# A change to a kernel

A Trainium2 kernel in raw Bass. Each change is traced through the code before it is run; then its result is given, and at the end why.

## The inputs

From the reference program:

~~~python
kernel_name = 'mk_adaln_attn_ffn_d1_seqx_r8_3f3c92'
~~~

The reference program's inputs, by name, type and shape:

~~~text
x: float32 [8, 128, 512]
itok_B_3_7: int32 [8]
itok_B_0_2: int32 [8]
L0_cond_weight: float32 [8, 512, 512]
L0_attn_Wq: float32 [512, 512]
L0_attn_Wk: float32 [512, 128]
L0_attn_Wv: float32 [512, 128]
L0_attn_Wo: float32 [512, 512]
L0_attn_cos: float32 [512, 16]
L0_attn_sin: float32 [512, 16]
L0_cond2_W: float32 [512, 512]
L0_cond2_lora_A: float32 [5, 512, 32]
L0_cond2_lora_B_w: float32 [512, 32]
L0_ffn_W_base: float32 [512, 512]
L0_ffn_b_base: float32 [512]
L0_ffn_W_router: float32 [8, 512]
L0_ffn_A: float32 [8, 16, 512]
L0_ffn_B: float32 [8, 512, 16]
~~~

## The kernel

This version passes the check below. Parts that the changes do not touch are left out, as marked.

~~~python
from contextlib import ExitStack
import concourse.bass as bass
from concourse import mybir
ALU = mybir.AluOpType
ACT = mybir.ActivationFunctionType
AX_X = mybir.AxisListType.X
AX_XY = mybir.AxisListType.XY
F32 = mybir.dt.float32
F32R = mybir.dt.float32r
U32 = mybir.dt.uint32
I32 = mybir.dt.int32
BF16 = mybir.dt.bfloat16
P = 128
MASKED = -3.0e38
def build_program(nc, x, x_t, cond_ids, lora_ids, cond_w_t, w_q, w_kv, w_o, cos, sin, w2, lora_a, lora_b,
                  base_t, base_bias, router_t, experts_a_t, experts_b, out):
    BATCH, T, D = x.shape
    assert T == P
    KT = D // P
    HD = cos.shape[1]
    KV = w_kv.shape[1] // 2
    GROUPS = KV // HD
    PER = D // KV
    HEADS = GROUPS * PER
    PAIRS = GROUPS // 2
    TILE = 2 * HD
    assert KV == P and TILE == 32 and PAIRS == 4 and PER == 4
    EXPERTS = router_t.shape[1]
    RANK = experts_a_t.shape[1] // EXPERTS
    LR = lora_a.shape[2]
    GATES = EXPERTS + EXPERTS * RANK
    NCOND, NLORA = cond_w_t.shape[0], lora_a.shape[0]
    QK = D + KV
    QKV = D + 2 * KV
    FFN = GATES + D
    HALF = FFN // 2
    LEFT = D - HALF
    SCORE_SCALE = float(HD) ** -0.5
    LORA_SCALE = 16 / 32
    MOE_SCALE = 32 / 16
    with ExitStack() as ctx:
        def sb(name, shape, dt=F32):
            return ctx.enter_context(nc.sbuf_tensor(name, shape, dt))
        def sem(name):
            return ctx.enter_context(nc.semaphore(name))
        assert P // LR == 4
        LOW_X, LOW_B, LOW_A = 1, 2, 3
        class Pair:
            def __init__(self, hi, lo):
                self.hi, self.lo = hi, lo
        def pair(name, shape):
            return Pair(sb(name + "_hi", shape, F32R), sb(name + "_lo", shape, F32R))
        bank = [ctx.enter_context(nc.psum_tensor(f"bank{i}", [P, 512], F32)) for i in range(8)]
        s_ps = bank[0:4]
        c_ps, d_ps, x_ps, y_ps = bank[4:8]
        SIDE = slice(D - P, D)
# ... lines 57 to 64 left out
        shared = sb("shared", [P, 2 * KT * FFN], F32R)
        def part(at, size):
            return shared[:, at:at + KT * size].rearrange("p (k n) -> p k n", k=KT)
        ffn_w = Pair(part(0, FFN), part(KT * FFN, FFN))
# ... lines 69 to 80 left out
        low_ts = lambda r: low_t_last if r == LAST else low_t
# ... lines 82 to 166 left out
        q_done, kv_done, rope_q, rope_k, qk_ready, v_ready = (sem("q_done"), sem("kv_done"), sem("rope_q"),
                                                              sem("rope_k"), sem("qk_ready"), sem("v_ready"))
# ... lines 169 to 175 left out
        x1t_done, x1t_hi, x1t_lo = sem("x1t_done"), sem("x1t_hi"), sem("x1t_lo")
        low_done, low_hi, low_rested, low_lo = sem("low_done"), sem("low_hi"), sem("low_rested"), sem("low_lo")
# ... lines 178 to 181 left out
        FUSED = 2 * (KT + 1)
# ... lines 183 to 194 left out
        LAST = BATCH - 1
        ROUNDS = range(1, LAST - 1)
        batch = lambda b: 0 <= b < BATCH
# ... lines 198 to 201 left out
            def load_condition(g):
                n = sp.value_load(ids[0:1, g:g + 1], min_val=0, max_val=NCOND - 1)
                if g == 1:
                    sp.wait_ge(cond_lo_first, KT)
                else:
                    sp.wait_ge(cond_lo, KT * (g - 1))
                sp.wait_ge(xt_lo, g)
                sp.dma_start(cond_raw[:, :, :],
                             cond_w_t[bass.ds(n, 1), :, :].rearrange("a (k p) o -> p (a k) o", p=P)
                             ).then_inc(cond_in, 16)
                sp.dma_start(xt_raw[:, :, :], x_t[g:g + 1, :, :].rearrange("a (k p) s -> p (a k) s", p=P)
                             ).then_inc(xt_in, 16)
            def load_batch(b):
                n = sp.value_load(ids[0:1, b + BATCH:b + BATCH + 1], min_val=0, max_val=NLORA - 1)
                if b > 0:
                    sp.wait_ge(a_lo, b)
                sp.dma_start(a_raw[:, :, :], lora_a[bass.ds(n, 1), :, :].rearrange("a (k p) r -> p (a k) r", p=P)
                             ).then_inc(a_in, 16)
                if b > 0:
                    sp.wait_ge(x1_ready, b)
                sp.dma_start(x_nat[:, :], x[b:b + 1, :, :].rearrange("a s d -> s (a d)")).then_inc(x_in, 16)
            def store(q):
                sp.wait_ge(out_ready, q + 1)
                sp.dma_start(out[q:q + 1, :, :].rearrange("a s d -> s (a d)"), out_sb[:, :]).then_inc(out_free, 16)
# ... lines 226 to 250 left out
            def later_weights():
                sp.dma_start(bias_row[:, :], base_bias.partition_broadcast(P)).then_inc(bias_in, 16)
                sp.dma_start(stage_c[:, :], experts_b).then_inc(b_in, 16)
                sp.wait_ge(w2_lo, KT)
                sp.dma_start(stage_b[:, :].rearrange("p (k n) -> p k n", k=KT),
                             w_o.rearrange("(k p) n -> p k n", p=P)).then_inc(o_in, 16)
# ... lines 257 to 280 left out
        def _(pool):
# ... lines 282 to 303 left out
            def split_xt(g):
                pool.wait_ge(xt_hi, g + 1)
                pool.tensor_tensor(xt.lo[:, :, :], xt_raw[:, :, :], f32(xt.hi[:, :, :]), ALU.subtract
                                   ).then_inc(xt_lo, 1)
            def split_condition(g, k):
                pool.wait_ge(cond_hi, KT * g + k + 1)
                pool.tensor_tensor(cond_w.lo[:, k, :], cond_raw[:, k, :], f32(cond_w.hi[:, k, :]), ALU.subtract
                                   ).then_inc(cond_lo, 1)
            def split_output():
                for k in range(KT):
                    pool.wait_ge(o_hi, k + 1)
                    pool.tensor_tensor(o_w.lo[:, k, :], stage_b[:, k * D:(k + 1) * D], f32(o_w.hi[:, k, :]),
                                       ALU.subtract).then_inc(o_lo, 1)
            def split_experts():
                pool.wait_ge(b_hi, 1)
                pool.tensor_tensor(moe_b.lo, stage_c[:, :], f32(moe_b.hi), ALU.subtract).then_inc(b_lo, 1)
            def split_a(b):
                pool.wait_ge(a_hi, b + 1)
                pool.tensor_tensor(lora_aws(b)[:, :, LOW_A, :], a_raw[:, :, :], f32(lora_aws(b)[:, :, 0, :]), ALU.subtract
                                   ).then_inc(a_lo, 1)
            def add_rotated(f, multiplied, at, w):
                pool.wait_ge(multiplied, f + 1)
                pool.tensor_tensor(qk[:, at:at + w], rope_a[:, at:at + w], rope_b[:, at:at + w], ALU.add
                                   ).then_inc(qk_ready, 1)
            def add_bias(r):
                if r == 0:
                    pool.wait_ge(bias_in, 16)
                pool.wait_ge(x1_ready, r + 1)
                if 0 < r < LAST:
                    pool.wait_ge(out_ready, r)
                pool.tensor_tensor(x1_biases(r), x1[:, :], bias_row[:, :], ALU.add).then_inc(x1b_ready, 1)
            tables()
            split_xt(0)
            for f in range(2):
                split_condition(f + 1, 0)
                split_condition(f + 1, 1)
                add_rotated(f, rope_k, D, KV)
                add_rotated(f, rope_q, 0, D)
                split_condition(f + 1, 2)
                split_condition(f + 1, 3)
                split_xt(f + 1)
            for t in ROUNDS:
# ... lines 346 to 352 left out
                if batch(f):
                    add_rotated(f, rope_k, D, KV)
                    add_rotated(f, rope_q, 0, D)
                if prep:
# ... lines 357 to 361 left out
            split_a(LAST - 2)
            add_rotated(LAST, rope_k, D, KV)
            add_rotated(LAST, rope_q, 0, D)
            add_bias(LAST - 2)
# ... lines 366 to 369 left out
        def _(act):
            def copy(out, in_, scale=1.0):
                return nc.scalar.activation(out, in_, ACT.Copy, scale=scale)
            def split_xt(g):
                act.wait_ge(xt_in, 16 * (g + 1))
                copy(flat(xt.hi), flat(xt_raw)).then_inc(xt_hi, 1)
            def split_condition(g, ks):
                for k in ks:
                    if g == 0:
                        act.wait_ge(cond_first_in[k], 16)
                    else:
                        act.wait_ge(cond_in, 16 * g)
                    copy(cond_w.hi[:, k, :], cond_raw[:, k, :]).then_inc(cond_hi, 1)
            def split_qkv(k):
                act.wait_ge(qkv_in[k], 32)
                copy(qkv_w.hi[:, k, :], stage_a[:, k * QKV:(k + 1) * QKV]).then_inc(qkv_hi, 1)
            def split_rank():
                act.wait_ge(lb_in, 16)
                copy(lora_bw.hi[:, :, :, :], four_times(lora_b_raw)).then_inc(lb_hi, 1)
            def split_second(k):
                act.wait_ge(w2_in[k], 16)
                copy(w2_w.hi[:, k, :], stage_b[:, k * D:(k + 1) * D]).then_inc(w2_hi, 1)
            def split_ffn(k):
                act.wait_ge(ffn_in, 32)
                act.wait_ge(base_in[k], 16)
                copy(ffn_w.hi[:, k, :], stage_d[:, k * FFN:(k + 1) * FFN]).then_inc(ffn_hi, 1)
            def split_fused(n):
                act.wait_ge(fused, n + 1)
                to = lora_g[:, fused_cols[n % 2]] if n < 2 else fused_w.hi[:, n // 2 - 1, fused_cols[n % 2]]
                copy(to, fused_ps(n)).then_inc(fused_hi, 1)
            def split_output():
                act.wait_ge(o_in, 16)
                act.wait_ge(fused, FUSED)
                for k in range(KT):
                    copy(o_w.hi[:, k, :], stage_b[:, k * D:(k + 1) * D]).then_inc(o_hi, 1)
                act.wait_ge(b_in, 16)
                copy(moe_b.hi, stage_c[:, :]).then_inc(b_hi, 1)
            def split_a(b):
                act.wait_ge(a_in, 16 * (b + 1))
                copy(lora_aws(b)[:, :, 0:LOW_A, :], a_raw[:, :, :].unsqueeze(2).broadcast_to([P, KT, LOW_A, LR])
                     ).then_inc(a_hi, 1)
            def exp_top(q):
                act.wait_ge(gating, 6 * q + 4)
                nc.scalar.activation(top_exp[:, :], top_less[:, :], ACT.Exp).then_inc(top_exped, 1)
            def copy_c(f):
                act.wait_ge(c_done, f + 1)
                copy(turn[:, :], y_ps[:, :]).then_inc(c_copied, 1)
            def split_hidden(q):
                act.wait_ge(ht_done, q + 1)
                copy(hidden_t.hi, hidden_ps(q)[:, SIDE]).then_inc(ht_hi, 1)
            def split_c(f):
                act.wait_ge(ct_done, f + 1)
                copy(flat(c_t.hi), y_ps[:, :]).then_inc(ct_hi, 1)
            def spread_maxima(t):
                if t > 0:
                    act.wait_ge(scored_t, 8 * t)
                act.wait_ge(max_t, t + 1)
                for p in range(PER):
                    last = copy(max_rows[:, p, :], max_ps(t)[:, SIDE], own_p[:, p:p + 1])
                last.then_inc(max_spread, 1)
            def split_context(r):
                act.wait_ge(ctx_normed, r + 1)
                copy(flat(ctx_t.hi), ctx_n[:, :]).then_inc(ctx_hi, 1)
            def copy_v(f):
                act.wait_ge(kv_done, f + 1)
                if f == 0:
                    act.wait_ge(zeroed, 9)
                v = d_ps[:, KV:2 * KV].rearrange("s (j e d) -> s j e d", e=2, d=HD)
                for e in range(2):
                    copy(v_ones[f % 2][e][:, :, 0, :], v[:, :, e, :]).then_inc(v_ready, 1)
            def split_qk(f):
                act.wait_ge(qkt_done, f + 1)
                if f == 0:
                    act.wait_ge(owns_made, 3)
                for e in range(2):
                    copy(k_pad[f % 2].hi[:, e, :], d_ps[:, SIDE], own_e[:, e:e + 1]).then_inc(k_hi, 1)
                copy(flat(q_t[f % 2].hi), y_ps[:, :], SCORE_SCALE).then_inc(q_hi, 1)
            def exp_scores(t, e):
                if t == 0:
                    act.wait_ge((qkv_lo, ffn_lo)[e], KT)
                if t > 0:
                    act.wait_ge(ctx_done, 2 * t - 1 + e)
                for j in range(PAIRS):
                    act.wait_ge(scored_t, 8 * t + PAIRS * e + j + 1)
                    nc.scalar.activation(probs_t[e][j], s_ps[j][:, :], ACT.Exp).then_inc(exped, 1)
            def split_x1(r):
                act.wait_ge(x1t_done, r + 1)
                copy(flat(x1_ts(r).hi), attn_ps(r)[:, :]).then_inc(x1t_hi, 1)
            def split_low(r):
                act.wait_ge(low_done, r + 1)
                copy(low_ts(r), d_ps[:, 0:P], LORA_SCALE).then_inc(low_hi, 1)
            split_rank()
            split_xt(0)
            for k in range(KT):
                split_ffn(k)
            split_condition(0, range(KT))
            split_fused(0)
            split_second(0)
            split_second(1)
            copy_c(0)
            split_second(2)
            split_second(3)
            split_fused(1)
            split_c(0)
            split_qkv(0)
            split_qkv(1)
            split_fused(2)
            split_qkv(2)
            split_fused(3)
            split_qkv(3)
            split_fused(4)
            split_condition(1, range(2))
            copy_v(0)
            split_condition(1, range(2, KT))
            split_fused(5)
            split_xt(1)
            split_fused(6)
            split_qk(0)
            split_fused(7)
            copy_c(1)
            split_c(1)
            split_condition(2, range(KT))
            split_xt(2)
            copy_v(1)
            spread_maxima(0)
            exp_scores(0, 0)
            split_qk(1)
            split_fused(8)
            exp_scores(0, 1)
            split_fused(9)
            split_a(0)
            split_output()
            for t in ROUNDS:
                f, r, q, g = t + 1, t - 1, t - 2, t + 2
                prep = batch(f) and batch(g)
                if batch(q):
                    exp_top(q)
                if batch(f):
                    copy_c(f)
                if batch(q):
                    split_hidden(q)
                if batch(f):
                    split_c(f)
                if prep:
                    split_condition(g, range(KT))
                    split_xt(g)
                if batch(f):
                    copy_v(f)
                if batch(t):
                    spread_maxima(t)
                if batch(r):
                    split_context(r)
                if batch(t):
                    exp_scores(t, 0)
                if batch(f):
                    split_qk(f)
                if batch(r):
                    split_x1(r)
                if batch(t):
                    exp_scores(t, 1)
                if batch(r):
                    split_low(r)
                if batch(t):
                    split_a(t)
            b, c, d = LAST - 2, LAST - 1, LAST
            exp_top(b - 1)
            copy_c(d)
            split_hidden(b - 1)
            split_c(d)
            copy_v(d)
            spread_maxima(c)
            split_context(b)
            exp_scores(c, 0)
            split_qk(d)
            exp_scores(c, 1)
            split_x1(b)
            split_low(b)
            split_a(c)
            exp_top(b)
            spread_maxima(d)
            exp_scores(d, 0)
            split_context(c)
            exp_scores(d, 1)
            split_hidden(b)
            split_a(d)
            split_x1(c)
            split_context(d)
            split_low(c)
            split_x1(d)
            split_low(d)
            exp_top(c)
            split_hidden(c)
            exp_top(d)
            split_hidden(d)
        @block.vector
        def _(dve):
            def low_of(lo, value, hi):
                return nc.vector.tensor_tensor(lo, value, f32(hi), ALU.subtract)
            def owns():
                dve.wait_ge(tables_made, 1)
                nc.vector.tensor_reduce(own_e[:, :], ident[:, :].rearrange("r (j e d) -> r e j d", e=2, d=HD), AX_XY,
                                        ALU.add).then_inc(owns_made, 1)
# ... lines 572 to 583 left out
            def split_condition(k):
                dve.wait_ge(cond_hi, k + 1)
                low_of(cond_w.lo[:, k, :], cond_raw[:, k, :], cond_w.hi[:, k, :]).then_inc(cond_lo_first, 1)
            def split_qkv(k):
                dve.wait_ge(qkv_hi, k + 1)
                low_of(qkv_w.lo[:, k, :], stage_a[:, k * QKV:(k + 1) * QKV], qkv_w.hi[:, k, :]).then_inc(qkv_lo, 1)
            def sign_sin():
                dve.wait_ge(tables_in, 32)
                nc.vector.tensor_scalar(rope_sin[:, 0:HD // 2], rope_sin[:, 0:HD // 2], -1.0, None, ALU.mult
                                        ).then_inc(sin_signed, 1)
            def split_rank():
                dve.wait_ge(lb_hi, 1)
                low_of(lora_bw.lo[:, :, :, :], four_times(lora_b_raw), lora_bw.hi[:, :, :, :]).then_inc(lb_lo, 1)
            def split_second(k):
                dve.wait_ge(w2_hi, k + 1)
                low_of(w2_w.lo[:, k, :], stage_b[:, k * D:(k + 1) * D], w2_w.hi[:, k, :]).then_inc(w2_lo, 1)
            def split_ffn(k):
                dve.wait_ge(ffn_hi, k + 1)
                low_of(ffn_w.lo[:, k, :], stage_d[:, k * FFN:(k + 1) * FFN], ffn_w.hi[:, k, :]).then_inc(ffn_lo, 1)
            def split_fused(n):
                dve.wait_ge(fused_hi, n + 1)
                cols = fused_cols[n % 2]
                if n < 2:
                    rows = slice(LOW_B * LR, (LOW_B + 1) * LR)
                    low_of(lora_g[rows, cols], fused_ps(n)[rows, :], lora_g[rows, cols]).then_inc(fused_lo, 1)
                else:
                    low_of(fused_w.lo[:, n // 2 - 1, cols], fused_ps(n), fused_w.hi[:, n // 2 - 1, cols]
                           ).then_inc(fused_lo, 1)
            def maxima(t, p):
                dve.wait_ge(scored, PER * t + (2 if p < 2 else PER))
                if t > 0 or p > 1:
                    dve.wait_ge(maxed, HEADS * t + 2 * PAIRS * (p - 1))
                nc.vector.memset(waited[0:1, p:p + 1], 0.0)
                for j in range(PAIRS):
                    for e in range(2):
                        at = (p % 2) * 2 * P + e * P
                        nc.vector.tensor_tensor_reduce(thrown[:, p % 2, j, e, :], s_ps[j][:, at:at + P], causal[:, :], -1.0,
                                                       -MASKED, ALU.add, ALU.min,
                                                       neg_max[:, j, 2 * p + e:2 * p + e + 1]).then_inc(maxed, 1)
            def split_maxima(t):
                if t > 0:
                    dve.wait_ge(max_t, t)
                dve.wait_ge(maxed, HEADS * (t + 1))
                nc.vector.tensor_copy(max_cols[:, :, 0, :].bitcast(F32R), neg_max[:, :, :]).then_inc(max_split, 1)
                dve.wait_ge(max_split, 2 * t + 1)
                nc.vector.tensor_tensor(max_cols[:, :, 1, :], neg_max[:, :, :], max_cols[:, :, 0, :], ALU.subtract
                                        ).then_inc(max_split, 1)
            def turn_context(r, e):
                dve.wait_ge(ctx_done, 2 * r + e + 1)
                if r > 0:
                    dve.wait_ge(ctx_scaled, 2 * r - 1 + e)
                nc.vector.transpose(turned[e][:, :, :, :].rearrange("q b s d -> q (b s d)"), ctx_ps(r, e)[:, :]
                                    ).then_inc(ctx_turned, 1)
            def scale_context(r, e):
                dve.wait_ge(ctx_turned, 2 * r + e + 1)
                nc.vector.reciprocal(inv_sum[:, e, :], turned[e][:, :, 1, 0]).then_inc(inverted, 1)
                dve.wait_ge(inverted, 2 * r + e + 1)
                if r > 0:
                    dve.wait_ge(ctx_normed, r)
                nc.vector.tensor_tensor(scaled[:, :, e, :], turned[e][:, :, 0, :],
                                        inv_sum[:, e, :].unsqueeze(2).broadcast_to([P, D // TILE, HD]), ALU.mult
                                        ).then_inc(ctx_scaled, 1)
            def turn_back(r):
                dve.wait_ge(ctx_scaled, 2 * (r + 1))
                if r > 0:
                    dve.wait_ge(ctx_lo, r)
                nc.vector.transpose(ctx_n[:, :], scaled[:, :, :, :].rearrange("q b e d -> q (b e d)")
                                    ).then_inc(ctx_normed, 1)
            def split_context(r):
                dve.wait_ge(ctx_hi, r + 1)
                low_of(flat(ctx_t.lo), ctx_n[:, :], flat(ctx_t.hi)).then_inc(ctx_lo, 1)
            def split_c(f):
                dve.wait_ge(ct_hi, f + 1)
                low_of(flat(c_t.lo), y_ps[:, :], flat(c_t.hi)).then_inc(ct_lo, 1)
            def rotate(f, src, at, n):
                half = HD // 2
                head = lambda tile, at: tile[:, at:at + n * HD].rearrange("s (h d) -> s h d", d=HD)
                tab = lambda tile, lo, w: tile[:, lo:lo + w].unsqueeze(1).broadcast_to([P, n, w])
                nc.vector.tensor_tensor(head(rope_a, at), head(src, 0), tab(rope_cos, 0, HD), ALU.mult)
                for to, frm in ((0, half), (half, 0)):
                    last = nc.vector.tensor_tensor(head(rope_b, at)[:, :, to:to + half],
                                                   head(src, 0)[:, :, frm:frm + half],
                                                   tab(rope_sin, to, half), ALU.mult)
                return last
            def rotate_q(f):
                dve.wait_ge(q_done, f + 1)
                if f == 0:
                    dve.wait_ge(sin_signed, 1)
                else:
                    dve.wait_ge(qkt_done, f)
                rotate(f, y_ps, 0, D // HD).then_inc(rope_q, 1)
            def rotate_k(f):
                dve.wait_ge(v_ready, 2 * (f + 1))
                if f == 0:
                    dve.wait_ge(sin_signed, 1)
                else:
                    dve.wait_ge(qkt_done, f)
                rotate(f, d_ps, D, GROUPS).then_inc(rope_k, 1)
            def split_k(f):
                dve.wait_ge(k_hi, 2 * (f + 1))
                for e in range(2):
                    nc.vector.scalar_tensor_tensor(k_pad[f % 2].lo[:, e, :], d_ps[:, SIDE], own_e[:, e:e + 1],
                                                   f32(k_pad[f % 2].hi[:, e, :]), ALU.mult, ALU.subtract
                                                   ).then_inc(k_lo, 1)
            def split_q(f):
                dve.wait_ge(q_hi, f + 1)
                nc.vector.scalar_tensor_tensor(flat(q_t[f % 2].lo), y_ps[:, :], SCORE_SCALE,
                                               f32(flat(q_t[f % 2].hi)), ALU.mult, ALU.subtract).then_inc(q_lo, 1)
            def add_x(r):
                dve.wait_ge(attn_done, r + 1)
                dve.wait_ge(x_in, 16 * (r + 1))
                if r > 0:
                    dve.wait_ge(x1b_ready, r)
                nc.vector.tensor_tensor(x1[:, :], attn_ps(r)[:, :], x_nat[:, :], ALU.add).then_inc(x1_ready, 1)
            def split_x1(r):
                dve.wait_ge(x1t_hi, r + 1)
                low_of(flat(x1_ts(r).lo), attn_ps(r)[:, :], flat(x1_ts(r).hi)).then_inc(x1t_lo, 1)
            def split_low(r):
                rows = slice(LOW_X * LR, (LOW_X + 1) * LR)
                dve.wait_ge(low_hi, r + 1)
                nc.vector.scalar_tensor_tensor(low_rest[rows, :], d_ps[rows, 0:P], LORA_SCALE, f32(low_ts(r)[rows, :]),
                                               ALU.mult, ALU.subtract).then_inc(low_rested, 1)
                dve.wait_ge(low_rested, r + 1)
                nc.vector.scalar_tensor_tensor(low_ts(r)[rows, :], d_ps[rows, P:2 * P], LORA_SCALE, low_rest[rows, :],
                                               ALU.mult, ALU.add).then_inc(low_lo, 1)
            def choose_experts(q):
                n = 6 * q
                dve.wait_ge(gates_done, q + 1)
                nc.vector.tensor_copy(gates[:, :], left_ps(q)[:, 0:GATES]).then_inc(gating, 1)
                dve.wait_ge(gating, n + 1)
                nc.vector.tensor_reduce(neg_top[:, :], gates[:, 0:EXPERTS], AX_X, ALU.max, negate=True
                                        ).then_inc(gating, 1)
                nc.vector.max(top[:, :], gates[:, 0:EXPERTS]).then_inc(gating, 1)
                dve.wait_ge(gating, n + 3)
                nc.vector.tensor_scalar(top_less[:, :], top[:, 0:2], neg_top[:, 0:1], None, ALU.add
                                        ).then_inc(gating, 1)
                nc.vector.max_index(top_at[:, :], top[:, :], gates[:, 0:EXPERTS]).then_inc(gating, 1)
                dve.wait_ge(gating, n + 5)
                nc.vector.tensor_copy(top_no[:, :], top_at[:, 0:2]).then_inc(gating, 1)
            def add_x_base(q):
                dve.wait_ge(x1b_ready, q + 1)
                nc.vector.tensor_tensor(x1_bias[:, 0:LEFT], base_ps(q)[:, GATES:HALF], x1_bias[:, 0:LEFT], ALU.add
                                        ).then_inc(x_base_added, 1)
            def gate_hidden(q):
# ... lines 728 to 732 left out
                dve.wait_ge(hidden_ready, n + 2)
                nc.vector.tensor_scalar(top_w[:, :], top_exp[:, :], top_inv[:, 0:1], MOE_SCALE, ALU.mult, ALU.mult
                                        ).then_inc(hidden_ready, 1)
                dve.wait_ge(hidden_ready, n + 3)
                dve.wait_ge(gating, n + 6)
                for i in range(2):
                    last = nc.vector.tensor_scalar(pick[:, i, :], expert_no[:, :], top_no[:, i:i + 1],
                                                   top_w[:, i:i + 1], ALU.is_equal, ALU.mult)
                last.then_inc(hidden_ready, 1)
                dve.wait_ge(hidden_ready, n + 4)
                nc.vector.tensor_tensor(gate[:, :], pick[:, 0, :], pick[:, 1, :], ALU.add).then_inc(hidden_ready, 1)
                dve.wait_ge(hidden_ready, n + 5)
                nc.vector.tensor_tensor(hidden[:, :].rearrange("s (e n) -> s e n", n=RANK),
                                        gates[:, EXPERTS:GATES].rearrange("s (e n) -> s e n", n=RANK),
                                        gate[:, :].unsqueeze(2).broadcast_to([P, EXPERTS, RANK]), ALU.mult
                                        ).then_inc(hidden_ready, 1)
            def split_hidden(q):
                dve.wait_ge(ht_hi, q + 1)
                low_of(hidden_t.lo, hidden_ps(q)[:, SIDE], hidden_t.hi).then_inc(ht_lo, 1)
            def add_out(q):
                dve.wait_ge(ffn_done, q + 1)
                dve.wait_ge(x_base_added, q + 1)
                dve.wait_ge(out_free, 16 * (q + 1))
                nc.vector.tensor_tensor(out_sb[:, LEFT:], right_ps(q)[:, 0:HALF], x1_bias[:, LEFT:], ALU.add)
                nc.vector.tensor_tensor(out_sb[:, 0:LEFT], right_ps(q)[:, HALF:D], x1_bias[:, 0:LEFT], ALU.add
                                        ).then_inc(out_ready, 1)
            def add_last():
                dve.wait_ge(x1b_ready, BATCH)
                dve.wait_ge(ffn_done, BATCH)
                nc.vector.tensor_tensor(out_last[:, LEFT:], right_ps(LAST)[:, 0:HALF], x1_bias_last[:, LEFT:], ALU.add
                                        ).then_inc(out_ready, 1)
                dve.wait_ge(ffn_done, BATCH + 1)
                nc.vector.tensor_tensor(out_last[:, 0:LEFT], base_ps(LAST)[:, GATES:HALF], x1_bias_last[:, 0:LEFT], ALU.add
                                        ).then_inc(out_ready, 1)
            owns()
# ... lines 768 to 876 left out
            maxima(d, 0)
            split_low(b)
            maxima(d, 1)
            choose_experts(b)
# ... lines 881 to 901 left out
            add_x(d)
            split_low(c)
            split_x1(d)
            choose_experts(c)
            add_x_base(c)
            split_low(d)
            gate_hidden(c)
            split_hidden(c)
# ... lines 910 to 915 left out
        def _(pe):
            def with_high(out, lhs, rhs, cols, landed=None):
                for k in range(KT):
                    if landed is not None:
                        pe.wait_ge(landed, k + 1)
                    nc.tensor.matmul(out, lhs.hi[:, k, :], rhs.hi[:, k, cols], start=(k == 0), stop=False)
                    nc.tensor.matmul(out, lhs.hi[:, k, :], rhs.lo[:, k, cols], start=False, stop=False)
            def with_low(out, lhs, rhs, cols, last=True):
                for k in range(KT):
                    mm = nc.tensor.matmul(out, lhs.lo[:, k, :], rhs.hi[:, k, cols], start=False,
                                          stop=(last and k == KT - 1))
                return mm
            def transposes(out, tile):
                for k in range(KT):
                    mm = nc.tensor.transpose(out[:, k * P:(k + 1) * P], tile[:, k * P:(k + 1) * P], ident[:, :])
                return mm
            passes = lambda a, b: ((a.hi, b.hi), (a.hi, b.lo), (a.lo, b.hi))
            def score(t, p):
# ... lines 934 to 943 left out
                        mm = nc.tensor.matmul(s_ps[j][:, at:at + 2 * P], query[tile_rows(j), p, :],
                                              key[tile_rows(j), :, :], start=(n == 0), stop=(n == 2))
                mm.then_inc(scored, 1)
            def transpose_maxima(t):
                pe.wait_ge(max_split, 2 * (t + 1))
                if t == 0:
                    pe.wait_ge(fused_lo, 8)
                if 0 < t < LAST:
                    pe.wait_ge(ctx_turned, 2 * t - 1)
                nc.tensor.transpose(max_ps(t)[:, SIDE], max_cols[:, :, :, :].rearrange("t j i h -> t (j i h)"), ident[:, :]
                                    ).then_inc(max_t, 1)
            def score_t(t, e):
                if e == 0:
                    pe.wait_ge(maxed, HEADS * (t + 1))
                    if t == 0:
                        pe.wait_ge(owns_made, 7)
                for j in range(PAIRS):
                    if e == 1:
                        pe.wait_ge(exped, 8 * t + j + 1)
                    for b in range(PAIRS):
                        nc.tensor.matmul(s_ps[j][tile_rows(b), :], ident_b[tile_rows(j), tile_rows(j)],
                                         later_b[tile_rows(j), b, :].unsqueeze(1).broadcast_to([TILE, PER, P]),
                                         start=True, stop=False)
                for key, query in passes(k_pad[t % 2], q_t[t % 2]):
                    for j in range(PAIRS):
                        nc.tensor.matmul(s_ps[j][:, :], key[tile_rows(j), e, :], query[tile_rows(j), :, :],
                                         start=False, stop=False)
                if e == 0:
                    pe.wait_ge(max_spread, t + 1)
                for j in range(PAIRS):
                    nc.tensor.matmul(s_ps[j][:, :], pick_max[e][tile_rows(j), :], max_rows[tile_rows(j), :, :],
                                     start=False, stop=True).then_inc(scored_t, 1)
            def context(r, e):
                if e == 0:
                    pe.wait_ge(v_ready, 2 * (r + 1))
                    if r == LAST:
                        pe.wait_ge(ctx_turned, 2 * r)
                    elif r == LAST - 1:
                        pe.wait_ge(q_lo, BATCH)
                    elif r > 0:
# ... lines 984 to 994 left out
            def condition(f):
# ... lines 996 to 999 left out
                for k in range(KT):
                    if f == 0:
                        pe.wait_ge(cond_lo_first, k + 1)
                    else:
                        pe.wait_ge(cond_lo, KT * (f - 1) + k + 1)
                    nc.tensor.matmul(y_ps[:, :], xt.hi[:, k, :], cond_w.hi[:, k, :], start=(k == 0), stop=False)
                    nc.tensor.matmul(y_ps[:, :], xt.hi[:, k, :], cond_w.lo[:, k, :], start=False, stop=False)
                    mm = nc.tensor.matmul(y_ps[:, :], xt.lo[:, k, :], cond_w.hi[:, k, :], start=False,
                                          stop=(k == KT - 1))
                mm.then_inc(c_done, 1)
            def transpose_c(f):
                pe.wait_ge(c_copied, f + 1)
                if f == 0:
                    pe.wait_ge(tables_made, 1)
                transposes(y_ps, turn).then_inc(ct_done, 1)
            def project_q(f):
                pe.wait_ge(ct_lo, f + 1)
                with_high(y_ps[:, :], c_t, qkv_w, slice(0, D), qkv_lo if f == 0 else None)
                with_low(y_ps[:, :], c_t, qkv_w, slice(0, D)).then_inc(q_done, 1)
            def project_kv(f):
                if f > 1:
                    pe.wait_ge(ctx_turned, 2 * (f - 1))
                with_high(d_ps[:, 0:2 * KV], c_t, qkv_w, slice(D, QKV))
                with_low(d_ps[:, 0:2 * KV], c_t, qkv_w, slice(D, QKV)).then_inc(kv_done, 1)
            def transpose_qk(f):
                pe.wait_ge(qk_ready, 2 * (f + 1))
                nc.tensor.transpose(d_ps[:, SIDE], qk[:, D:QK], ident[:, :])
                transposes(y_ps, qk).then_inc(qkt_done, 1)
            def project_out(r):
                pe.wait_ge(o_lo, KT)
                pe.wait_ge(ctx_hi, r + 1)
                if r == LAST:
                    pe.wait_ge(exped, 8 * BATCH)
                elif r == LAST - 1:
                    pe.wait_ge(ctx_turned, 2 * r + 1)
                elif r > 0:
                    pe.wait_ge(out_ready, r)
                with_high(attn_ps(r)[:, :], ctx_t, o_w, slice(0, D))
                pe.wait_ge(ctx_lo, r + 1)
                with_low(attn_ps(r)[:, :], ctx_t, o_w, slice(0, D)).then_inc(attn_done, 1)
            def transpose_x1(r):
                pe.wait_ge(x1_ready, r + 1)
                transposes(attn_ps(r), x1).then_inc(x1t_done, 1)
            def project_low(r):
                f = r + 2
                if batch(f):
                    pe.wait_ge(k_lo, 2 * (f + 1))
                if r == LAST - 1:
                    pe.wait_ge(ht_lo, r)
                if r == LAST:
                    pe.wait_ge(low_lo, r)
                pe.wait_ge(x1t_hi, r + 1)
                pe.wait_ge(x1t_lo, r + 1)
                pe.wait_ge(a_lo, r + 1)
                for k in range(KT):
                    mm = nc.tensor.matmul(d_ps[:, 0:2 * P], lora_aws(r)[:, k, :, :].rearrange("p a r -> p (a r)"),
                                          x1_boths(r)[:, k, :, :], start=(k == 0), stop=(k == KT - 1))
                mm.then_inc(low_done, 1)
            def ffn_high(r, n, to, part=slice(0, HALF)):
                if r == 0:
                    pe.wait_ge(fused_lo, FUSED)
                if n == 1 and r == LAST - 1:
                    pe.wait_ge(out_ready, r)
                if n == 0 and r == LAST - 1:
                    pe.wait_ge(ctx_turned, 2 * r + 3)
                pe.wait_ge(x1t_hi, r + 1)
                with_high(to[:, part], x1_ts(r), fused_w, slice(n * HALF + part.start, n * HALF + part.stop))
            def ffn_low(r, n, to, part=slice(0, HALF)):
                cols = slice(n * HALF + part.start, n * HALF + part.stop)
                with_low(to[:, part], x1_ts(r), fused_w, cols, last=False)
                pe.wait_ge(low_lo, r + 1)
                return nc.tensor.matmul(to[:, part], low_ts(r), lora_g[:, cols], start=False, stop=(n == 0 and part.start == 0))
            def project_ffn(r, n, to, part=slice(0, HALF)):
                ffn_high(r, n, to, part)
                return ffn_low(r, n, to, part)
            def transpose_hidden(q):
                pe.wait_ge(hidden_ready, 6 * (q + 1))
                if q == LAST - 2:
                    pe.wait_ge(max_spread, BATCH)
                nc.tensor.transpose(hidden_ps(q)[:, SIDE], hidden[:, :], ident[:, :]).then_inc(ht_done, 1)
            def finish_ffn(q):
                pe.wait_ge(b_lo, 1)
                pe.wait_ge(ht_hi, q + 1)
                left = (right_ps(q)[:, HALF:D], slice(0, LEFT), True)
                if q == LAST:
                    left = (base_ps(q)[:, GATES:HALF], slice(0, LEFT), False)
                for to, cols, first in ((right_ps(q)[:, 0:HALF], slice(LEFT, D), False), left):
                    nc.tensor.matmul(to, hidden_t.hi, moe_b.hi[:, cols], start=first, stop=False)
                    nc.tensor.matmul(to, hidden_t.hi, moe_b.lo[:, cols], start=False, stop=False)
                    if cols.start > 0:
                        pe.wait_ge(ht_lo, q + 1)
                    mm = nc.tensor.matmul(to, hidden_t.lo, moe_b.hi[:, cols], start=False, stop=True)
                    if q == LAST:
                        mm.then_inc(ffn_done, 1)
                if q < LAST:
                    mm.then_inc(ffn_done, 1)
            def fuse(n):
                if n == 0:
                    pe.wait_ge(lb_lo, 1)
                if n >= 2:
                    pe.wait_ge(fused_lo, n - 1 if n < FUSED - 1 else n)
                cols = fused_cols[n % 2]
                for k in range(KT):
                    if n == 0:
# ... lines 1104 to 1106 left out
                    if n < 2:
                        hi, lo = (w[:, k, :, :].rearrange("p a r -> p (a r)") for w in (lora_bw.hi, lora_bw.lo))
                    else:
                        rows = slice((n // 2 - 1) * P, n // 2 * P)
                        hi, lo = w2_w.hi[:, k, rows], w2_w.lo[:, k, rows]
                    nc.tensor.matmul(fused_ps(n), hi, ffn_w.hi[:, k, cols], start=(k == 0), stop=False)
                    nc.tensor.matmul(fused_ps(n), hi, ffn_w.lo[:, k, cols], start=False, stop=False)
                    mm = nc.tensor.matmul(fused_ps(n), lo, ffn_w.hi[:, k, cols], start=False, stop=(k == KT - 1))
                mm.then_inc(fused, 1)
            def warm_up(n):
                pe.wait_ge(tables_made, 1)
                for _ in range(n):
                    nc.tensor.matmul(d_ps[:, 0:P], ident[:, :], ident[:, :], start=True, stop=True)
            def keep_busy(n):
                for _ in range(n):
                    nc.tensor.matmul(d_ps[:, 0:D - P], ident_b[:, :], later_b[:, 0:PAIRS - 1, :], start=True, stop=True)
            warm_up(16)
            fuse(0)
# ... lines 1125 to 1130 left out
            project_q(0)
            project_kv(0)
            fuse(5)
            fuse(6)
# ... lines 1135 to 1142 left out
            project_q(1)
            project_kv(1)
            transpose_maxima(0)
            score_t(0, 0)
            fuse(8)
            transpose_qk(1)
            score_t(0, 1)
            fuse(9)
            score(1, 0)
            score(1, 1)
            for t in ROUNDS:
# ... lines 1154 to 1162 left out
                if batch(f):
                    transpose_c(f)
                if batch(t):
                    score(t, 2)
                    score(t, 3)
                if batch(q):
                    finish_ffn(q)
                if batch(r):
                    context(r, 1)
                if batch(f):
                    project_q(f)
                if batch(f):
                    project_kv(f)
                if batch(t):
                    transpose_maxima(t)
                    score_t(t, 0)
                if batch(r):
                    project_out(r)
                if batch(f):
                    transpose_qk(f)
                if batch(r):
                    transpose_x1(r)
                if batch(t):
                    score_t(t, 1)
                if batch(r):
                    project_low(r)
                    project_ffn(r, 0, left_ps(r)).then_inc(gates_done, 1)
                if batch(f):
                    score(f, 0)
                    score(f, 1)
                if batch(r):
                    project_ffn(r, 1, right_ps(r))
            b, c, d = LAST - 2, LAST - 1, LAST
            condition(d)
            context(b, 0)
            transpose_hidden(b - 1)
# ... lines 1199 to 1203 left out
            project_q(d)
            project_kv(d)
            transpose_maxima(c)
            score_t(c, 0)
            project_out(b)
            transpose_qk(d)
            score_t(c, 1)
            transpose_x1(b)
            context(c, 0)
# ... lines 1213 to 1221 left out
            transpose_maxima(d)
            score_t(d, 0)
            project_ffn(b, 1, right_ps(b))
            context(d, 0)
            score_t(d, 1)
            project_out(c)
            transpose_hidden(b)
# ... lines 1229 to 1237 left out
            project_ffn(c, 1, right_ps(c))
            project_ffn(d, 0, left_ps(d), slice(0, GATES)).then_inc(gates_done, 1)
            transpose_hidden(c)
            project_ffn(d, 0, base_ps(d), slice(GATES, HALF))
            finish_ffn(c)
            project_ffn(d, 1, right_ps(d))
            transpose_hidden(d)
            finish_ffn(d)
def kernel(x, itok_B_3_7, itok_B_0_2, L0_cond_weight, L0_attn_Wq, L0_attn_Wk, L0_attn_Wv, L0_attn_Wo, L0_attn_cos,
# ... lines 1247 to 1253 left out
    D = a["x"].shape[2]
    HD = a["L0_attn_cos"].shape[1]
    KV = a["L0_attn_Wk"].shape[1]
    GROUPS, PER = KV // HD, D // KV
# ... lines 1258 to 1279 left out
    aps = {n: nc.dram_tensor(n, v.shape, mybir.dt.from_np(v.dtype), kind="ExternalInput").ap()
           for n, v in arrays.items()}
    out = nc.dram_tensor("out", a["x"].shape, F32, kind="ExternalOutput").ap()
# ... lines 1283 to 1286 left out
~~~

## The check

Each version is built for the chip and then run in the instruction-level simulator with its race detector on. The run must end, and the outputs must be finite and agree with the reference within bounds. A version can fail by a data race, a semaphore race, a deadlock, NaN or inf, wrong values, a read of memory that it has not written, or a refusal by the build. The simulator fills memory that was never written with NaN and refuses most reads of bytes that still belong to an earlier tile.

## Change 1, to the kernel above

~~~diff
--- before.py
+++ after.py
@@ -406,6 +406,8 @@
                 copy(moe_b.hi, stage_c[:, :]).then_inc(b_hi, 1)
             def split_a(b):
                 act.wait_ge(a_in, 16 * (b + 1))
+                if 0 < b < LAST:
+                    act.wait_ge(low_done, b)
                 copy(lora_aws(b)[:, :, 0:LOW_A, :], a_raw[:, :, :].unsqueeze(2).broadcast_to([P, KT, LOW_A, LR])
                      ).then_inc(a_hi, 1)
             def exp_top(q):
@@ -432,17 +434,20 @@
                 copy(flat(ctx_t.hi), ctx_n[:, :]).then_inc(ctx_hi, 1)
             def copy_v(f):
                 act.wait_ge(kv_done, f + 1)
+                if f > 1:
+                    act.wait_ge(rope_k, f + 1)
                 if f == 0:
                     act.wait_ge(zeroed, 9)
                 v = d_ps[:, KV:2 * KV].rearrange("s (j e d) -> s j e d", e=2, d=HD)
                 for e in range(2):
                     copy(v_ones[f % 2][e][:, :, 0, :], v[:, :, e, :]).then_inc(v_ready, 1)
-            def split_qk(f):
+            def split_k(f):
                 act.wait_ge(qkt_done, f + 1)
                 if f == 0:
                     act.wait_ge(owns_made, 3)
                 for e in range(2):
                     copy(k_pad[f % 2].hi[:, e, :], d_ps[:, SIDE], own_e[:, e:e + 1]).then_inc(k_hi, 1)
+            def split_q(f):
                 copy(flat(q_t[f % 2].hi), y_ps[:, :], SCORE_SCALE).then_inc(q_hi, 1)
             def exp_scores(t, e):
                 if t == 0:
@@ -455,9 +460,6 @@
             def split_x1(r):
                 act.wait_ge(x1t_done, r + 1)
                 copy(flat(x1_ts(r).hi), attn_ps(r)[:, :]).then_inc(x1t_hi, 1)
-            def split_low(r):
-                act.wait_ge(low_done, r + 1)
-                copy(low_ts(r), d_ps[:, 0:P], LORA_SCALE).then_inc(low_hi, 1)
             split_rank()
             split_xt(0)
             for k in range(KT):
@@ -484,7 +486,8 @@
             split_fused(5)
             split_xt(1)
             split_fused(6)
-            split_qk(0)
+            split_k(0)
+            split_q(0)
             split_fused(7)
             copy_c(1)
             split_c(1)
@@ -493,7 +496,8 @@
             copy_v(1)
             spread_maxima(0)
             exp_scores(0, 0)
-            split_qk(1)
+            split_k(1)
+            split_q(1)
             split_fused(8)
             exp_scores(0, 1)
             split_fused(9)
@@ -513,22 +517,21 @@
                 if prep:
                     split_condition(g, range(KT))
                     split_xt(g)
+                if batch(t):
+                    spread_maxima(t)
+                if batch(r):
+                    split_context(r)
+                if batch(t):
+                    exp_scores(t, 0)
                 if batch(f):
                     copy_v(f)
-                if batch(t):
-                    spread_maxima(t)
-                if batch(r):
-                    split_context(r)
-                if batch(t):
-                    exp_scores(t, 0)
-                if batch(f):
-                    split_qk(f)
+                    split_k(f)
                 if batch(r):
                     split_x1(r)
+                if batch(f):
+                    split_q(f)
                 if batch(t):
                     exp_scores(t, 1)
-                if batch(r):
-                    split_low(r)
                 if batch(t):
                     split_a(t)
             b, c, d = LAST - 2, LAST - 1, LAST
@@ -540,10 +543,10 @@
             spread_maxima(c)
             split_context(b)
             exp_scores(c, 0)
-            split_qk(d)
+            split_k(d)
+            split_q(d)
             exp_scores(c, 1)
             split_x1(b)
-            split_low(b)
             split_a(c)
             exp_top(b)
             spread_maxima(d)
@@ -554,9 +557,7 @@
             split_a(d)
             split_x1(c)
             split_context(d)
-            split_low(c)
             split_x1(d)
-            split_low(d)
             exp_top(c)
             split_hidden(c)
             exp_top(d)
@@ -673,7 +674,10 @@
                     dve.wait_ge(qkt_done, f)
                 rotate(f, y_ps, 0, D // HD).then_inc(rope_q, 1)
             def rotate_k(f):
-                dve.wait_ge(v_ready, 2 * (f + 1))
+                if f < 2:
+                    dve.wait_ge(v_ready, 2 * (f + 1))
+                else:
+                    dve.wait_ge(kv_done, f + 1)
                 if f == 0:
                     dve.wait_ge(sin_signed, 1)
                 else:
@@ -700,6 +704,8 @@
                 low_of(flat(x1_ts(r).lo), attn_ps(r)[:, :], flat(x1_ts(r).hi)).then_inc(x1t_lo, 1)
             def split_low(r):
                 rows = slice(LOW_X * LR, (LOW_X + 1) * LR)
+                dve.wait_ge(low_done, r + 1)
+                nc.vector.tensor_scalar(low_ts(r), d_ps[:, 0:P], LORA_SCALE, None, ALU.mult).then_inc(low_hi, 1)
                 dve.wait_ge(low_hi, r + 1)
                 nc.vector.scalar_tensor_tensor(low_rest[rows, :], d_ps[rows, 0:P], LORA_SCALE, f32(low_ts(r)[rows, :]),
                                                ALU.mult, ALU.subtract).then_inc(low_rested, 1)
@@ -953,6 +959,10 @@
                 nc.tensor.transpose(max_ps(t)[:, SIDE], max_cols[:, :, :, :].rearrange("t j i h -> t (j i h)"), ident[:, :]
                                     ).then_inc(max_t, 1)
             def score_t(t, e):
+                mask_t(t, e)
+                passes_t(t, e)
+                less_maxima(t, e)
+            def mask_t(t, e):
                 if e == 0:
                     pe.wait_ge(maxed, HEADS * (t + 1))
                     if t == 0:
@@ -964,10 +974,12 @@
                         nc.tensor.matmul(s_ps[j][tile_rows(b), :], ident_b[tile_rows(j), tile_rows(j)],
                                          later_b[tile_rows(j), b, :].unsqueeze(1).broadcast_to([TILE, PER, P]),
                                          start=True, stop=False)
+            def passes_t(t, e):
                 for key, query in passes(k_pad[t % 2], q_t[t % 2]):
                     for j in range(PAIRS):
                         nc.tensor.matmul(s_ps[j][:, :], key[tile_rows(j), e, :], query[tile_rows(j), :, :],
                                          start=False, stop=False)
+            def less_maxima(t, e):
                 if e == 0:
                     pe.wait_ge(max_spread, t + 1)
                 for j in range(PAIRS):
@@ -1017,15 +1029,23 @@
                 with_high(y_ps[:, :], c_t, qkv_w, slice(0, D), qkv_lo if f == 0 else None)
                 with_low(y_ps[:, :], c_t, qkv_w, slice(0, D)).then_inc(q_done, 1)
             def project_kv(f):
+                project_kv_high(f)
+                project_kv_low(f)
+            def project_kv_high(f):
                 if f > 1:
                     pe.wait_ge(ctx_turned, 2 * (f - 1))
                 with_high(d_ps[:, 0:2 * KV], c_t, qkv_w, slice(D, QKV))
+            def project_kv_low(f):
                 with_low(d_ps[:, 0:2 * KV], c_t, qkv_w, slice(D, QKV)).then_inc(kv_done, 1)
             def transpose_qk(f):
                 pe.wait_ge(qk_ready, 2 * (f + 1))
+                pe.wait_ge(v_ready, 2 * (f + 1))
                 nc.tensor.transpose(d_ps[:, SIDE], qk[:, D:QK], ident[:, :])
                 transposes(y_ps, qk).then_inc(qkt_done, 1)
             def project_out(r):
+                project_out_high(r)
+                project_out_low(r)
+            def project_out_high(r):
                 pe.wait_ge(o_lo, KT)
                 pe.wait_ge(ctx_hi, r + 1)
                 if r == LAST:
@@ -1035,6 +1055,7 @@
                 elif r > 0:
                     pe.wait_ge(out_ready, r)
                 with_high(attn_ps(r)[:, :], ctx_t, o_w, slice(0, D))
+            def project_out_low(r):
                 pe.wait_ge(ctx_lo, r + 1)
                 with_low(attn_ps(r)[:, :], ctx_t, o_w, slice(0, D)).then_inc(attn_done, 1)
             def transpose_x1(r):
@@ -1065,8 +1086,14 @@
                 pe.wait_ge(x1t_hi, r + 1)
                 with_high(to[:, part], x1_ts(r), fused_w, slice(n * HALF + part.start, n * HALF + part.stop))
             def ffn_low(r, n, to, part=slice(0, HALF)):
+                ffn_low_half(r, n, to, part)
+                return ffn_rank(r, n, to, part)
+            def ffn_low_half(r, n, to, part=slice(0, HALF)):
                 cols = slice(n * HALF + part.start, n * HALF + part.stop)
+                pe.wait_ge(x1t_lo, r + 1)
                 with_low(to[:, part], x1_ts(r), fused_w, cols, last=False)
+            def ffn_rank(r, n, to, part=slice(0, HALF)):
+                cols = slice(n * HALF + part.start, n * HALF + part.stop)
                 pe.wait_ge(low_lo, r + 1)
                 return nc.tensor.matmul(to[:, part], low_ts(r), lora_g[:, cols], start=False, stop=(n == 0 and part.start == 0))
             def project_ffn(r, n, to, part=slice(0, HALF)):
@@ -1172,18 +1199,24 @@
                 if batch(f):
                     project_q(f)
                 if batch(f):
-                    project_kv(f)
+                    project_kv_high(f)
                 if batch(t):
                     transpose_maxima(t)
+                if batch(f):
+                    project_kv_low(f)
+                if batch(t):
                     score_t(t, 0)
                 if batch(r):
                     project_out(r)
                 if batch(f):
                     transpose_qk(f)
+                if batch(t):
+                    mask_t(t, 1)
                 if batch(r):
                     transpose_x1(r)
                 if batch(t):
-                    score_t(t, 1)
+                    passes_t(t, 1)
+                    less_maxima(t, 1)
                 if batch(r):
                     project_low(r)
                     project_ffn(r, 0, left_ps(r)).then_inc(gates_done, 1)
~~~

### Trace

1. Hunks in order.
   - ACT `split_a`: new wait `low_done >= b` for 0 < b < LAST; buffer `lora_aws(b)`.
   - ACT `copy_v`: for f > 1 a wait `rope_k >= f + 1`; reads `d_ps`, writes `v_ones`.
   - ACT `split_qk` becomes `split_k` and `split_q`; the latter has no wait.
   - ACT `split_low` goes; its copy into `low_ts(r)` moves to DVE as `tensor_scalar`.
   - The ACT round is reordered: maxima, context and exp e=0 precede `copy_v`; `split_x1` sits between `split_k` and `split_q`.
   - DVE `rotate_k` waits on `kv_done` instead of `v_ready` for f >= 2.
   - PE: `score_t`, `project_kv`, `project_out` and `ffn_low` are cut into parts; `transpose_qk` gains a `v_ready` wait, the FFN low half an `x1t_lo` wait.
   - The PE round puts `transpose_maxima(t)` between the halves of kv, and `mask_t(t, 1)` before `transpose_x1(r)`.

2. `split_a`. The removed ACT wait was `low_done >= r + 1` in `split_low(r)`, with r = t - 1, directly before `split_a(t)`. At t = 1 it gave `low_done >= 1`; the new wait with b = 1 gives 1. At t = LAST - 2 both give LAST - 2. In the tail `split_low(b)` gave LAST - 1 before `split_a(c)`, and the new wait gives LAST - 1. `split_a(d)` has no wait of its own, but follows `split_a(c)` on ACT and inherits LAST - 1, as before. So `project_low(b-1)` has finished with the shared rank weights before they are replaced.

3. `low_ts(r)` on DVE. Is an old reader overtaken? PE issues `project_ffn(r-1, 1)` before `project_low(r)`, and the Trainium skill's TensorE page states that MATMULs complete in program order; `low_done >= r + 1` therefore covers the last `ffn_rank` read. In the tail `project_ffn(b, 1)` is printed before the `project_ffn(c, 1)` that uses the next `low_t`, and `project_ffn(c, 0)` must also wait for it; the position of `project_low(c)` is in omitted lines not changed by the diff. Same-engine read after write: `.then_inc(low_hi, 1)` then `dve.wait_ge(low_hi, r + 1)` is present. VectorE may read PSUM, the output is in SBUF, and the `F32R` output is produced by DVE elsewhere too (`max_cols[...].bitcast(F32R)`). All 128 rows are written, as ACT did. The PE consumer waits `low_lo`, which follows `low_hi`.

4. Does removing the ACT read of `d_ps` uncover the bank? `project_low(r)` writes `d_ps[:, 0:2P]`; DVE now makes all reads of it in order, and `ffn_rank` waits `low_lo >= r + 1` on PE before the next round's `project_kv`. Tail `project_low(LAST)` waits `low_lo >= r`. No uncovered overwrite.

5. v and k rotation for f = 2 (t = 1). PE ends `project_kv_low(2)` with `kv_done` = 3. DVE `rotate_k` waits 3, reads `d_ps`, and its last multiply raises `rope_k` to 3. ACT waits `rope_k >= 3` and only then reads the v columns of the same bank, so the two readers do not meet; the PSUM page counts reads against reads as collisions. For f = 0, 1 the old order stands: `copy_v` first, `rotate_k` after `v_ready`. No cycle arises between the pair, since `rotate_k` no longer waits for v at f >= 2.

6. `transpose_qk(f)` writes `d_ps` SIDE. Formerly `qk_ready` implied `rope_k`, which implied `v_ready`. That implication is gone, and `pe.wait_ge(v_ready, 2 * (f + 1))` replaces it: 6 at f = 2, two increments per batch. The bank is free of ACT then.

7. `transpose_maxima(t)` inside the open kv group: is `max_ps(t)` `d_ps`? A transpose with its start would clear that bank's bits and kv_low would overwrite the high sum. The definition is left out. The waits speak: `transpose_maxima` waits `ctx_turned >= 2t - 1`, the e = 0 context of batch t - 1, and `fused_lo >= 8` at t = 0, a fused bank. `project_kv` waits `ctx_turned >= 2(f - 1)`, the e = 1 context. At t = 0, `project_kv(1)` takes `d_ps` with no fused wait just before. These point to a bank other than `d_ps`; the inserted transpose then leaves the kv bits alone.

8. Mask and passes. `mask_t(t, 1)` waits `exped >= 8t + j + 1`, set by `exp_scores(t, 0)`. Between mask and passes stands only `transpose_x1(r)` into `attn_ps(r)`; the `exped` wait in `project_out` suggests a score bank only for r = LAST, and the rounds end with r = LAST - 3. So the score group keeps its bits. `split_q` reads `y_ps` after `split_k` has waited `qkt_done` on the same queue.

9. ACT and PE against each other at t = 1. ACT `spread_maxima(1)` needs `max_t` = 2, issued on PE before kv_low; `split_context(0)` needs DVE; `exp_scores(1, 0)` needs PE's first score part, all before `transpose_qk(2)`. Then `copy_v(2)` and `split_k(2)` release, PE masks, `transpose_x1(0)` waits `x1_ready`, ACT `split_x1(0)` follows, then `split_q(2)`, and `exp_scores(1, 1)` meets `less_maxima(1, 1)`. PE needs `q_hi` of batch 2 only later. No ACT-PE cycle. The middle rounds repeat this with f, r shifted.

10. The DVE round and most of its tail are left out. Three orders would hang: `rotate_k(f)` before `split_maxima(t)`, since `kv_done` now follows the transpose; `split_q(f)` before `add_x(r)`, since `q_hi` now follows `split_x1(r)`; in the tail `split_context(b)` before `rotate_k(d)`, since ACT's `copy_v(d)` precedes `split_context(b)`. PE order (scores before q and kv, `project_out` before `transpose_qk`) makes the safe order natural for the first two. The third stays unsettled on the printed lines; no printed line shows a cycle.

11. FFN parts. `x1t_lo` waits r + 1 and DVE gives one per batch; `project_low(r)` already waits for the same. The cut functions issue the same matmuls with the same flags, and `ffn_rank` recomputes the same `cols`.

12. Weighing: steps 2 to 9 and 11 close. The riskiest new access is the transpose between kv halves together with `copy_v`'s late read of `d_ps`; the `v_ready` wait in `transpose_qk` closes the read, and the waits in step 7 place the maxima elsewhere. The remaining risk is a deadlock through unseen DVE order, or overwritten kv sums. The forecast is a pass.

Verdict before the run: it passes the check (chance of passing: 75 in 100).

### Result

The version passed the check.

## Why change 1 passed

A near version deadlocked:

~~~text
DeadlockException: Deadlock detected!
simulate(): machine quiescent with 18 timeline(s) still parked — deadlock:
  core 0 I-1070: parked on SemWait { wait: SyncWait { sync_type: semaphore, id: 190, ant_name: Some("low_done"), wait_mode: sem_ge_imm, wait_value: Some(7), wait_reg: None }, receive_overhead_ns: 8 }
  core 0 I-2109: parked on SemWait { wait: SyncWait { sync_type: semaphore, id: 188, ant_name: Some("x1t_hi"), wait_mode: sem_ge_imm, wait_value: Some(7), wait_reg: None }, receive_overhead_ns: 7 }
[cut]
~~~

From that version to this one:

~~~diff
--- before.py
+++ after.py
@@ -407,5 +407,5 @@
             def split_a(b):
                 act.wait_ge(a_in, 16 * (b + 1))
-                if b > 0:
+                if 0 < b < LAST:
                     act.wait_ge(low_done, b)
                 copy(lora_aws(b)[:, :, 0:LOW_A, :], a_raw[:, :, :].unsqueeze(2).broadcast_to([P, KT, LOW_A, LR])
~~~

The riskiest place is `split_a(d)` in the ACT tail, printed before `split_x1(c)`. A wait for `low_done >= LAST` there needs `project_low(c)` finished. On PE, `project_low(c)` waits `x1t_hi >= LAST`, which only `split_x1(c)` raises, behind `split_a(d)` on the same ACT queue. That is a cycle. The line that avoids it is `if 0 < b < LAST:`, which gives the last batch no wait.

The near version had `if b > 0:`, so its only extra wait was the one at `b == LAST`. The message shows `low_done` parked for 7 and `x1t_hi` parked for 7. Both fit LAST = 7: the first likely `split_a(LAST)`, the second likely DVE's `split_x1(c)`, though DVE's `split_low(c)` and PE's `project_low(c)` wait for the same two values. The message names neither function. The rule comes from the code: a wait must not need an increment that follows it on its own queue.

For the middle batches the new wait equals what the removed ACT `split_low(r)` gave: t in the rounds, LAST - 1 before `split_a(c)`. Dropping the wait at the last batch needs `lora_aws(LAST)` to be free while `project_low(c)` still reads its own weights. Its definition is left out; the printed `low_ts` has a separate `low_t_last` for the last batch, so a separate buffer here is likely too. The unchanged kernel ordered `split_a(d)` no more strongly.

On a chip. No chip run of this version is shown, and a pass in the simulator leaves that open.

The trace in hindsight. Step 2 came nearest but did not decide it: it found that `split_a(d)` has no wait of its own, without asking why, and no step met the cycle with `split_x1(c)`.

Step 2 is false where it ends on "`project_low(b-1)` has finished" for `split_a(d)`: LAST - 1 covers batches up to LAST - 2, while b - 1 there is LAST - 1, which is not covered.

Step 7's bank for the maxima, step 3's place of `project_low(c)` and step 10's DVE order rest on omitted lines. The pass settles step 10's deadlock doubt and, for the tested values, step 7's doubt in the simulator only.

To carry over. When a wait moves into a helper that is also called in an unrolled tail, evaluate it for the last batch and check that its increment does not depend on an instruction later on the same queue.
